# A change to a kernel

A Trainium2 kernel in raw Bass. Each change is traced through the code before it is run; then its result is given, and at the end why.

## The inputs

From the reference program:

~~~python
kernel_name = 'mk_adj_preln_d1_adj_r2_95023a'
_drawn_inputs = setup_inputs
def setup_inputs(seed: int=0):
    np.random.seed(seed)
    _w = jnp.asarray
    def _rec_inputs():
        import jax
        import jax.numpy as jnp
        _gk = jax.random.key(seed)
        x = -1.394e-06 + 0.9999 * jax.random.normal(jax.random.fold_in(_gk, 1), (4096, 256), jnp.float32)
        _a = jax.random.bernoulli(jax.random.fold_in(_gk, 2), 0.000976562, (4096, 4096))
        _a = jnp.logical_or(_a, jnp.swapaxes(_a, -1, -2))
        _a = jnp.logical_or(_a, jnp.eye(4096, dtype=bool))
        adj = _a
        return (x, adj)
    x, adj = _rec_inputs()
    def _L0_gnn_setup():
        import jax, jax.numpy as jnp
        import numpy as np
        import math
        N = 4096
        D_IN = 256
        LOCAL_D = 256
        GLOBAL_D = 256
        key = jax.random.key(seed)
        ks = jax.random.split(key, 16)
        s = 1.0 / math.sqrt(D_IN)
        adj = jax.random.bernoulli(ks[0], 0.01, (N, N))
        adj = adj | jnp.eye(N, dtype=bool)
        return {'adj_matrix': adj, 'x': jax.random.normal(ks[1], (N, D_IN), jnp.float32), 'masked_x': jax.random.normal(ks[2], (N, D_IN), jnp.float32), 'Wlq': jax.random.normal(ks[3], (D_IN, LOCAL_D), jnp.float32) * s, 'Wlk': jax.random.normal(ks[4], (D_IN, LOCAL_D), jnp.float32) * s, 'Wlv': jax.random.normal(ks[5], (D_IN, D_IN), jnp.float32) * s, 'blv': jax.random.normal(ks[6], (D_IN,), jnp.float32) * 0.01, 'Wgq': jax.random.normal(ks[7], (D_IN, GLOBAL_D), jnp.float32) * s, 'Wgk': jax.random.normal(ks[8], (D_IN, GLOBAL_D), jnp.float32) * s, 'Wgv': jax.random.normal(ks[9], (D_IN, D_IN), jnp.float32) * s, 'bgv': jax.random.normal(ks[10], (D_IN,), jnp.float32) * 0.01, 'Wes': jax.random.normal(ks[11], (D_IN, 1), jnp.float32) * s, 'Wev': jax.random.normal(ks[12], (D_IN, D_IN), jnp.float32) * s, 'bev': jax.random.normal(ks[13], (D_IN,), jnp.float32) * 0.01}
    _L0_gnn_all = _L0_gnn_setup()
    _L0_gnn_in = {k: v for k, v in _L0_gnn_all.items() if k in ('masked_x', 'Wlq', 'Wlk', 'Wlv', 'blv', 'Wgq', 'Wgk', 'Wgv', 'bgv', 'Wes', 'Wev', 'bev')}
    del _L0_gnn_all
    return {'x': x, 'adj': adj, 'L0_gnn_masked_x': _L0_gnn_in['masked_x'], 'L0_gnn_Wlq': _L0_gnn_in['Wlq'], 'L0_gnn_Wlk': _L0_gnn_in['Wlk'], 'L0_gnn_Wlv': _L0_gnn_in['Wlv'], 'L0_gnn_blv': _L0_gnn_in['blv'], 'L0_gnn_Wgq': _L0_gnn_in['Wgq'], 'L0_gnn_Wgk': _L0_gnn_in['Wgk'], 'L0_gnn_Wgv': _L0_gnn_in['Wgv'], 'L0_gnn_bgv': _L0_gnn_in['bgv'], 'L0_gnn_Wes': _L0_gnn_in['Wes'], 'L0_gnn_Wev': _L0_gnn_in['Wev'], 'L0_gnn_bev': _L0_gnn_in['bev']}
def setup_inputs(seed=0):
    import zlib
    import numpy as np
    out = dict(_drawn_inputs(seed))
    spreads = {}
    factors = {'L0_gnn_blv': 8.0,
     'L0_gnn_Wgq': 4.893,
     'L0_gnn_Wgk': 5.133,
     'L0_gnn_Wgv': 2.667,
     'L0_gnn_bgv': 8.0,
     'L0_gnn_bev': 64.0}
    for name, (base, spread) in spreads.items():
        noise = np.random.default_rng([zlib.crc32(name.encode()), seed]).standard_normal(out[name].shape)
        drawn = base * np.exp(spread * noise) if base else spread * noise
        out[name] = jnp.asarray(drawn.astype(out[name].dtype))
    for name, factor in factors.items():
        out[name] = (out[name] * factor).astype(out[name].dtype)
    return out
~~~

## The kernel

This version passes the check below. Parts that the changes do not touch are left out, as marked.

~~~python
from contextlib import ExitStack
import concourse.bass as bass
from concourse import mybir
P = 128
F32, F16, U8, I32 = mybir.dt.float32, mybir.dt.float16, mybir.dt.uint8, mybir.dt.int32
ALU, ACT = mybir.AluOpType, mybir.ActivationFunctionType
AX_X = mybir.AxisListType.X
BLOCK = 512
CPB = BLOCK // P
GROUP = 2 * BLOCK
CPG = GROUP // P
H_SCALE = 2.0 ** 10
Q_TOP = 2.0 ** 12
W_SCALE = 2.0 ** 14
V_SCALE = 2.0 ** 10
LN_P_SCALE = 10.397207708399179
EPS = 1e-5
MASKED = 1e9
TINY = 1e-18
def build(nc, x, adj, mxT, mx, WlqT, WlkT, Wlv, blv, WgqT, WgkT, Wgv, bgv, Wes, Wev, bev, out):
    N, D = x.shape
    T = N // P
    NB = N // BLOCK
    NG = N // GROUP
    DC = D // P
    NP = T // 2
    NPER = NP * NG
    PC = 12
    QH = 3
    LAG_E = 5
    LAG_V = 6
    NS = 5
    NPT = 3
    NBI = 3
    XG = 4
    LAST = 2 * NG * (NP - 1)
    END = LAST - 4
    SCALE = float(D) ** -0.5
# ... lines 39 to 44 left out
    with ExitStack() as ctx:
        def sb(name, shape, dt=F32):
            return ctx.enter_context(nc.sbuf_tensor(name, shape, dt))
        def psum(name, shape, dt=F32):
            return ctx.enter_context(nc.psum_tensor(name, shape, dt))
        def sem(name):
            return ctx.enter_context(nc.semaphore(name))
# ... lines 52 to 69 left out
        p_base = sb("p_base", [P, 2 * GROUP])
        p_hl = p_base[:, :].bitcast(F16).rearrange("p (u a k) -> p u a k", u=2, a=2)
        h32 = p_base[:, :].rearrange("p (g j d) -> p g j d", g=2, j=CPB)
        pT_base = sb("pT_base", [P, NPT * GROUP])
        pT = pT_base[:, :].bitcast(F16).rearrange("p (u a c q) -> p u a c q", u=NPT, a=2, q=P)
        wq_t, wk_t, wgq_t, wgk_t = (
            pT_base[:, i * 2 * D:(i + 1) * 2 * D].rearrange("p (c d) -> p c d", c=DC) for i in range(4))
# ... lines 77 to 130 left out
        w_cl = sb("w_cl", [P, 1])
        w_scale = sb("w_scale", [P, 1])
        w_pow = sb("w_pow", [P, 1])
        v_unit = sb("v_unit", [P, 1])
        rmax = sb("rmax", [P, 2])
        rclamp = sb("rclamp", [P, 2])
        rpow = sb("rpow", [P, 2])
        cq = sb("cq", [P, 2, 2])
        invc = sb("invc", [P, 4, 2])
        big = sb("big", [P, 2, 2, 2])
        gs_es = sb("gs_es", [P, 4, 2, 2])
        ges = sb("ges", [P, 4, 2])
        bmax = sb("bmax", [P, 2, 2, NB])
        mloc = sb("mloc", [P, 2])
        mrow = sb("mrow", [P, 2])
        mtop = sb("mtop", [P, 2])
        negm = sb("negm", [P, 2, 2])
        psums = sb("psums", [P, 2, 2, NG])
        mass = sb("mass", [P, 2, 2, 3])
        den = sb("den", [P, 2])
        rden = sb("rden", [P, 2])
        r_u = sb("r_u", [P, 2])
        w3 = sb("w3", [P, 2, 2])
        wes = sb("wes", [P, 2])
        nrm = sb("nrm", [P, 2])
        ncl = sb("ncl", [P, 2])
        nscale = sb("nscale", [P, 2])
        npow = sb("npow", [P, 2])
        unw = sb("unw", [P, 2])
        mmax = sb("mmax", [P, 2])
        mcl = sb("mcl", [P, 2])
        mscale = sb("mscale", [P, 2])
        mpow = sb("mpow", [P, 2])
        mu = sb("mu", [P, 4, 2, 2])
        rtrue = sb("rtrue", [P, 2])
        cqs = sb("cqs", [P, 2])
        s_x = [sem(f"s_x{i}") for i in range(XG)]
        s_hT = [sem(f"s_hT{i}") for i in range(NB)]
        s_qT = [sem(f"s_qT{i}") for i in range(2)]
        s_pT = [sem(f"s_pT{i}") for i in range(NPT)]
        s_pT_end = [sem(f"s_pT_end{i}") for i in range(2 * NG)]
        s_xm_end, s_r_end, s_e_end, s_rest_end, s_t_end = (
            sem(n) for n in ("s_xm_end", "s_r_end", "s_e_end", "s_rest_end", "s_t_end"))
        s_adj = [sem(f"s_adj{i}") for i in range(2)]
        s_wqk, s_wg, s_wgv, s_wlv, s_wev, s_bc = (
            sem(n) for n in ("s_wqk", "s_wg", "s_wgv", "s_wlv", "s_wev", "s_bc"))
        s_mxq, s_mxq1, s_mxf, s_xm, s_next, s_out = (
            sem(n) for n in ("s_mxq", "s_mxq1", "s_mxf", "s_xm", "s_next", "s_out"))
        s_const = sem("s_const")
        s_bn, s_mv, s_sd, s_rs, s_nb = (sem(n) for n in ("s_bn", "s_mv", "s_sd", "s_rs", "s_nb"))
        s_h, s_hhi, s_hlo = sem("s_h"), sem("s_hhi"), sem("s_hlo")
        s_x0_half, s_tr, s_thi, s_tlo = (sem(n) for n in ("s_x0_half", "s_tr", "s_thi", "s_tlo"))
        s_qfirst, s_cq0, s_qtr, s_qthi, s_qtlo = (sem(n) for n in ("s_qfirst", "s_cq0", "s_qtr", "s_qthi", "s_qtlo"))
        s_mps, s_m = sem("s_mps"), sem("s_m")
        s_wtop, s_wsum, s_wcl, s_wscale, s_vunit, s_whi, s_wlo = (
            sem(n) for n in ("s_wtop", "s_wsum", "s_wcl", "s_wscale", "s_vunit", "s_whi", "s_wlo"))
        s_vp, s_vhi, s_vlo = sem("s_vp"), sem("s_vhi"), sem("s_vlo")
        s_xbar, s_xrow, s_gk, s_gstep, s_gev, s_side, s_sidec, s_ges = (
            sem(n) for n in ("s_xbar", "s_xrow", "s_gk", "s_gstep", "s_gev", "s_side", "s_sidec", "s_ges"))
        s_q, s_rowscale, s_cq, s_invc, s_big, s_gsc = (
            sem(n) for n in ("s_q", "s_rowscale", "s_cq", "s_invc", "s_big", "s_gsc"))
        s_qf, s_qs, s_qhi, s_qlo = (sem(n) for n in ("s_qf", "s_qs", "s_qhi", "s_qlo"))
        s_t1, s_t2, s_t4, s_t3, s_tw = (sem(n) for n in ("s_t1", "s_t2", "s_t4", "s_t3", "s_tw"))
        s_bias = sem("s_bias")
        s_p1, s_p2, s_p3, s_p4, s_p5, s_p6, s_p7 = (sem(f"s_p{i}") for i in range(1, 8))
        s_a11, s_a12, s_a22 = sem("s_a11"), sem("s_a12"), sem("s_a22")
        s_o11, s_o12, s_o21, s_o22 = sem("s_o11"), sem("s_o12"), sem("s_o21"), sem("s_o22")
        s_max, s_negm = sem("s_max"), sem("s_negm")
        s_exp, s_ge, s_phi, s_plo, s_pv = (sem(n) for n in ("s_exp", "s_ge", "s_phi", "s_plo", "s_pv"))
        s_den, s_w, s_e, s_c1, s_c2, s_r, s_fin = (
            sem(n) for n in ("s_den", "s_w", "s_e", "s_c1", "s_c2", "s_r", "s_fin"))
        s_nrm, s_nsum, s_ncl, s_nscale, s_unw, s_mwhi, s_mwlo, s_wvhi, s_wvlo = (
            sem(n) for n in ("s_nrm", "s_nsum", "s_ncl", "s_nscale", "s_unw", "s_mwhi", "s_mwlo", "s_wvhi", "s_wvlo"))
        s_mr, s_mmax, s_mcl, s_mscale, s_mpow, s_mu, s_ms, s_mhi, s_mlo, s_mT = (
            sem(n) for n in ("s_mr", "s_mmax", "s_mcl", "s_mscale", "s_mpow", "s_mu", "s_ms", "s_mhi", "s_mlo", "s_mT"))
        s_wes = sem("s_wes")
        s_ru, s_top = sem("s_ru"), sem("s_top")
        block = ctx.enter_context(nc.Block())
        def plain(g, c, b, hl):
            return hT[:, (2 * g + b) * CPB:(2 * g + b + 1) * CPB, hl * DC + c, :]
        def mixed(g, f, hl):
            return hW[:, g, f, hl]
        A21, A22, A11, A12, S1, S2, S3, S4 = range(8)
        def ring(count, size):
            return 16 * (count // size + 1)
        def wino(p):
            return PC <= p < NPER
        def low_on_dve(u):
            return u // 2 + LAG_E < PC
        V_AT = {2: (0, 1, 2), 3: (3, 4), 4: (5,), 5: (6, 7), 6: (8,), 7: (9, 10), 8: (11,), 9: tuple(range(12, 16))}
        V_OUT_AT = {4: (0, 1, 2), 5: (3, 4), 6: (5, 6, 7), 7: (8,)}
        BIAS_AT = {4: (2, 3), 5: (4,), 6: (5,), 7: (6,)}
        OUT_AT = {5: (2,), 6: (3,), 7: (4,)}
        X_AT = {1: (4, 5), 2: (6,), 3: (7,)}
        Q1_AT = 7
        HALVES = 3
        TP = 2
        WARM = 8
        WARM_2 = 6
        def rows_done(g):
            return g + 1 + min(g + 1, HALVES)
        def keys_ready(k):
            if k < TP:
                return s_tlo, 2 * (k + 1)
            return s_hT[k], 32 if k < HALVES else 16
        def turn_bank(g, i):
            return (ps_v[:, :], ps_w[:, :], ps_q[:, 0], ps_q[:, 1])[2 * g + i]
        def turn_q_bank(t):
            return (ps_u[:, 1, 0:D], ps_x[:, 1, 0:D])[t]
        def turn_keys(g, i, hl):
            k = g * CPB + 2 * i
            return hT[:, k:k + 2, hl * DC:(hl + 1) * DC]
        def q_ready(n):
            return 16 * (n // 2 + n % 2)
        def stat_step(g, i=0):
            return i + 1 if g == 0 else g + 2
        def v_bank(n):
            return (ps_u[:, 1], ps_q[:, 1], ps_q[:, 0])[n % 3]
        def p_rows(u):
            if u < END:
                return p_hl[:, u % 2]
            k = (u - END) % 5
            return p_hl[:, k] if k < 2 else p_more[:, (2 * NPER - 3 + k - 2) % NBI]
        def p_turned(u):
            if u < LAST or u >= LAST + 6:
                return pT[:, u % NPT]
            return pT_more[:, u - LAST]
        def mx_home(n):
            return mx_homes[(n - QH) % 4]
        def scale_steps(n):
            return 3 * min(n, 1) + 3 * min(n, QH) + 5 * max(n - QH, 0)
        def t_rows(n):
            return end_rows[:, 0] if n == NP - 2 else t_sb[:, :, :]
        def turned(u):
            return (s_pT[u % NPT], ring(u, NPT)) if u < LAST else (s_pT_end[u - LAST], 16)
        @block.sync
        def _(sp):
            def load_x(g):
                if g >= XG:
                    sp.wait_ge(s_h, CPB * (g - XG + 1))
                    sp.wait_ge(s_bn, CPB * (g - XG + 1))
                if g == 0:
                    sp.dma_start(xg[:, 0, 0:2], x_groups[0][:, 0:2]).then_inc(s_x0_half, 16)
                    return
                sp.dma_start(xg[:, g % XG], x_groups[g]).then_inc(s_x[g % XG], 16)
            def transpose_h(g):
                if g < HALVES:
                    for i in range(2):
                        sp.wait_ge(s_hlo, 2 * g + i + 1)
                        k = g * CPB + 2 * i
                        sp.dma_start_transpose(hT[:, k:k + 2].rearrange("p k c q -> p (k c) q"),
                                               h_rows[:, k:k + 2].rearrange("p k d -> p (k d)")).then_inc(s_hT[g], 16)
                    return
                sp.wait_ge(s_hhi, rows_done(g))
                sp.wait_ge(s_hlo, rows_done(g))
                sp.dma_start_transpose(
                    hT[:, g * CPB:(g + 1) * CPB].rearrange("p k c q -> p (k c) q"),
                    h_rows[:, g * CPB:(g + 1) * CPB].rearrange("p k d -> p (k d)")).then_inc(s_hT[g], 16)
            def transpose_q(n):
                sp.wait_ge(s_qlo, n)
                if n >= 2:
                    sp.wait_ge(s_p4, NG * (n - 1))
                    sp.wait_ge(s_p7, NG * (n - 1))
                if NG * n >= PC:
                    sp.dma_start_transpose(qT[:, n % 2], q_hl[:, :, :, :].rearrange("p a f d -> p (a f d)")
                                           ).then_inc(s_qT[n % 2], 16)
                else:
                    sp.dma_start_transpose(qT[:, n % 2, 0:8],
                                           q_hl[:, :, :, :].rearrange("p a f d -> p (a f d)")[:, 0:8 * P]
                                           ).then_inc(s_qT[n % 2], 16)
            def transpose_p(u):
                sp.wait_ge(s_plo, u + 1)
                if u >= LAST + 6:
                    sp.wait_ge(s_pv, LAST - 1)
                elif u >= LAST:
                    sp.wait_ge(s_p4, NPER)
                elif u >= NPT:
                    sp.wait_ge(s_pv, u - NPT + 1)
                elif u == 1:
                    sp.wait_ge(s_gstep, 1)
                sp.dma_start_transpose(p_turned(u).rearrange("p a c q -> p (a c) q"),
                                       p_rows(u).rearrange("p a k -> p (a k)")).then_inc(turned(u)[0], 16)
            def load_adj(p):
                if p >= 2:
                    sp.wait_ge(s_bias, 2 * (p - 1))
                n, g = p // NG, p % NG
                sp.dma_start(adj8[:, p % 2], adj_pairs[n][:, :, g * GROUP:(g + 1) * GROUP]).then_inc(s_adj[p % 2], 16)
            def load_mxT_q(n):
                if n == 1:
                    sp.dma_start(mxT_f[:, :, :, :], mxT_pairs[n]).then_inc(s_mxq1, 16)
                    return
                if n >= 2:
                    sp.wait_ge(s_q, n)
                    sp.wait_ge(s_side, 1)
                sp.dma_start(mxT_q[:, :, :, :], mxT_pairs[n]).then_inc(s_mxq, 16)
            def load_mxT_f(n):
                sp.wait_ge(s_side, 1)
                if n >= 1:
                    sp.wait_ge(s_e, n)
                sp.dma_start(mxT_f[:, :, :, :], mxT_pairs[n]).then_inc(s_mxf, 16)
            def load_mx(n):
                sp.wait_ge(s_qlo, n - 1)
                sp.dma_start(mx_rows, mx_pairs[n]).then_inc(s_mr, 16)
            def transpose_mx(n):
                sp.wait_ge(s_mlo, n - QH + 1)
                if n == QH:
                    sp.wait_ge(s_q, QH)
                elif n == QH + 1:
                    sp.wait_ge(s_t4, NG)
                elif n == QH + 2:
                    sp.wait_ge(s_t3, NG)
                elif n == QH + 3:
                    sp.wait_ge(s_e, QH)
                else:
                    sp.wait_ge(s_e, n - 3)
                sp.dma_start_transpose(mx_home(n).rearrange("p t a c q -> p (t a c) q"),
                                       mx_hl.rearrange("p t a d -> p (t a d)")).then_inc(s_mT, 16)
            def load_rows(n):
                if n == NP - 2:
                    sp.wait_ge(s_qlo, NP - 1)
                    sp.dma_start(next_rows[:, 0], x_pairs[n]).then_inc(s_next, 16)
                    sp.dma_start(next_rows[:, 1], mx_pairs[n]).then_inc(s_next, 16)
                    return
# ... lines 354 to 358 left out
            def store(n):
                sp.wait_ge(s_fin, n + 1)
                sp.dma_start(out_pairs[n], t_rows(n)).then_inc(s_out, 16)
            def cols(w):
                return w.rearrange("(c p) d -> p c d", p=P)
# ... lines 364 to 430 left out
        def _(pool):
# ... lines 432 to 456 left out
            def forms(out_ap, a, b, op):
                if step[0]:
                    pool.wait_ge(s_tw, step[0])
                nc.gpsimd.tensor_tensor(out_ap, a, b, op).then_inc(s_tw, 1)
                step[0] += 1
            def split(src, hi, lo, done):
                pool.wait_ge(s_tw, step[0])
                nc.gpsimd.tensor_copy(hi, src).then_inc(s_tw, 1)
                step[0] += 1
                pool.wait_ge(s_tw, step[0])
                nc.gpsimd.tensor_tensor(lo, src, hi, ALU.subtract).then_inc(done, 1)
            def keys_t1(g):
                for b in (2 * g, 2 * g + 1):
                    pool.wait_ge(*keys_ready(b))
                if g:
                    pool.wait_ge(s_t4, g)
                forms(twv[:, 0], plain(g, 0, 1, 0), plain(g, 0, 1, 1), ALU.add)
                forms(twv[:, 0], twv[:, 0], plain(g, 0, 0, 0), ALU.subtract)
                forms(twv[:, 0], twv[:, 0], plain(g, 0, 0, 1), ALU.subtract)
                split(tw[:, 0], mixed(g, 0, 0), mixed(g, 0, 1), s_t1)
            def keys_t2(g):
                forms(twv[:, 1], plain(g, 1, 1, 0), plain(g, 1, 1, 1), ALU.add)
                forms(twv[:, 1], twv[:, 1], twv[:, 0], ALU.subtract)
                split(tw[:, 1], mixed(g, 1, 0), mixed(g, 1, 1), s_t2)
            def keys_t4(g):
                pool.wait_ge(s_t1, g + 1)
                pool.wait_ge(s_t2, g + 1)
                forms(twv[:, 0], plain(g, 1, 0, 0), twv[:, 1], ALU.subtract)
                forms(twv[:, 0], twv[:, 0], plain(g, 1, 0, 1), ALU.add)
                split(tw[:, 0], mixed(g, 2, 0), mixed(g, 2, 1), s_t4)
            def keys_t3(g):
                if g == 0:
                    pool.wait_ge(s_t4, NG)
                else:
                    pool.wait_ge(s_t3, g)
                pool.wait_ge(s_p3, PC - NG + g + 1)
                pool.wait_ge(s_p7, PC - NG + g + 1)
                forms(twv[:, 0], plain(g, 1, 1, 0), plain(g, 1, 1, 1), ALU.add)
                forms(twv[:, 0], twv[:, 0], plain(g, 0, 1, 0), ALU.subtract)
                forms(twv[:, 0], twv[:, 0], plain(g, 0, 1, 1), ALU.subtract)
                split(twv[:, 0], plain(g, 0, 1, 0), plain(g, 0, 1, 1), s_t3)
            def q_sums(n):
                pool.wait_ge(s_qf, 2 * n + 3)
                m = n - PC // NG
                nc.gpsimd.tensor_tensor(f32q[:, S1], f32q[:, A21], f32q[:, A22], ALU.add).then_inc(s_qs, 1)
                nc.gpsimd.tensor_tensor(f32q[:, S3], f32q[:, A11], f32q[:, A21], ALU.subtract).then_inc(s_qs, 1)
                pool.wait_ge(s_qs, 4 * m + 1)
                nc.gpsimd.tensor_tensor(f32q[:, S2], f32q[:, S1], f32q[:, A11], ALU.subtract).then_inc(s_qs, 1)
                pool.wait_ge(s_qs, 4 * m + 3)
                nc.gpsimd.tensor_tensor(f32q[:, S4], f32q[:, A12], f32q[:, S2], ALU.subtract).then_inc(s_qs, 1)
            def mx_low(n):
                pool.wait_ge(s_mhi, n - QH + 1)
                nc.gpsimd.tensor_tensor(mx_hl[:, :, 1], mx_rows, mx_hl[:, :, 0], ALU.subtract).then_inc(s_mlo, 1)
            def q_low(n):
                pool.wait_ge(s_qhi, n)
                if NG * n >= PC:
                    nc.gpsimd.tensor_tensor(q_hl[:, 1], f32q[:, 1:8], q_hl[:, 0], ALU.subtract).then_inc(s_qlo, 1)
                else:
                    nc.gpsimd.tensor_tensor(q4[:, 1], f32q[:, 0:4], q4[:, 0], ALU.subtract).then_inc(s_qlo, 1)
            q4 = q_hl[:, :, :, :].rearrange("p a f d -> p (a f d)")[:, 0:8 * P].rearrange("p (a f d) -> p a f d", a=2, d=P)
            def p_low(u):
                p = u // 2
                pool.wait_ge(s_phi, u + 1)
                if u and low_on_dve(u - 1):
                    pool.wait_ge(s_plo, u)
                nc.gpsimd.tensor_tensor(p_rows(u)[:, 1], s32[:, p % NS, u % 2], p_rows(u)[:, 0], ALU.subtract
                                        ).then_inc(s_plo, 1)
            def finish(n):
                pool.wait_ge(s_top, n + 1)
                if n == NP - 2:
                    pool.wait_ge(s_next, 32)
                else:
                    pool.wait_ge(s_xm, 32 * (n + 1))
                rows = next_rows if n == NP - 2 else xm
                nc.gpsimd.tensor_tensor(t_rows(n), t_rows(n), rows[:, 0], ALU.add).then_inc(s_fin, 1)
            def mask_bias_first(u):
                pool.wait_ge(s_bias, 1)
                nc.gpsimd.tensor_scalar(bias[:, u].rearrange("p b k -> p (b k)"), adj8[:, 0, u], big[:, 0, 0, u:u + 1],
                                        big[:, 0, 1, u:u + 1], ALU.mult, ALU.add).then_inc(s_bias, 1)
            for g in range(NB):
                h_low(g)
                if g == 2:
                    mask_bias_first(1)
            q_low(1)
            keys_t1(0)
            keys_t2(0)
            keys_t4(0)
            for p in range(4, NPER + LAG_E):
                u = 2 * (p - LAG_E)
                live = 0 <= u < 2 * NPER and not low_on_dve(u)
                n = (p + 2) // NG
                if p % NG == 2 and 2 <= n < NP and NG * n >= PC:
                    q_sums(n)
                if live:
                    p_low(u)
                if p % NG == 2 and 2 <= n < NP:
                    q_low(n)
                if p in (PC - 2, PC - 1):
                    keys_t3(p - PC + 2)
                if p == NPER + 2:
                    finish(NP - 3)
                if live:
                    p_low(u + 1)
                if p % NG == 3 and QH <= (p + 5) // NG < NP:
                    mx_low((p + 5) // NG)
                n = (p - 12) // NG
                if p % NG == 0 and 0 <= n < NP and n != NP - 3:
# ... lines 564 to 576 left out
        def _(act):
# ... lines 578 to 597 left out
            def turn_high(g, i):
                act.wait_ge(s_tr, 2 * g + i + 1)
                nc.scalar.activation(turn_keys(g, i, 0), turn_bank(g, i).rearrange("p (k c q) -> p k c q", k=2, c=DC), ACT.Copy
                                     ).then_inc(s_thi, 1)
            def q_first(t):
                act.wait_ge(*((s_cq, 1) if t else (s_cq0, 1)))
                at = (A11, A21)[t]
                nc.scalar.activation(f32q[:, at:at + 2], ps_q[:, t, 0:D].rearrange("p (c d) -> p c d", c=DC), ACT.Copy,
                                     scale=cq[:, 0, t:t + 1]).then_inc(s_qf, 1)
            def q_turn_high(t):
                act.wait_ge(s_qtr, t + 1)
                at = (A11, A21)[t]
                nc.scalar.activation(qT[:, 0, at:at + 2], turn_q_bank(t).rearrange("p (c q) -> p c q", c=DC),
                                     ACT.Copy).then_inc(s_qthi, 1)
            def q_keep():
                act.wait_ge(s_q, 2)
                nc.scalar.activation(f32q[:, 4:8].rearrange("p (t c) d -> p t c d", t=2)[:, ::-1],
                                     ps_u[:, 0].rearrange("p (t c d) -> p t c d", t=2, c=DC), ACT.Copy
                                     ).then_inc(s_qf, 1)
            def v_high(n):
                act.wait_ge(s_vp, n + 1)
                nc.scalar.activation(v_rows[:, 2 * n:2 * n + 2, 0:D],
                                     v_bank(n).rearrange("p (k d) -> p k d", k=2), ACT.Copy,
                                     scale=V_SCALE / (H_SCALE * W_SCALE)).then_inc(s_vhi, 1)
# ... lines 622 to 630 left out
            def weights_high():
                act.wait_ge(s_nscale, 1)
                act.wait_ge(s_gev, 5)
                nc.scalar.activation(m_hl[:, 0], mge[:, :, :], ACT.Copy, scale=nscale[:, 0:1]).then_inc(s_mwhi, 1)
            def wev_high():
                act.wait_ge(s_mwlo, 1)
                act.wait_ge(s_q, QH)
                nc.scalar.activation(wev_hl[:, 0], wev_sb[:, :, :], ACT.Copy, scale=nscale[:, 1:2]).then_inc(s_wvhi, 1)
            def mx_high(n):
                act.wait_ge(s_mscale, n - QH + 1)
                act.wait_ge(s_qT[(n - 1) % 2], q_ready(n - 1))
                for t in range(2):
                    nc.scalar.activation(mx_rows[:, t], mx_rows[:, t], ACT.Copy, scale=mscale[:, t:t + 1]).then_inc(s_ms, 1)
                act.wait_ge(s_ms, 2 * (n - QH + 1))
                nc.scalar.activation(mx_hl[:, :, 0], mx_rows, ACT.Copy).then_inc(s_mhi, 1)
# ... lines 646 to 653 left out
                    nc.scalar.activation(q4[:, 0], f32q[:, 0:4], ACT.Copy).then_inc(s_qhi, 1)
            q4 = q_hl[:, :, :, :].rearrange("p a f d -> p (a f d)")[:, 0:8 * P].rearrange("p (a f d) -> p a f d", a=2, d=P)
            def mask_bias(u):
                p, t = u // 2, u % 2
                n = p // NG
                if t == 0:
                    act.wait_ge(s_adj[p % 2], ring(p, 2))
                    act.wait_ge(s_big, 2 * n + 2)
                if u == 2:
                    act.wait_ge(s_bias, 2)
                if u >= NBI:
                    v = u - NBI
                    if v % 2 == 0:
                        act.wait_ge(s_o11, v // 2 + 1)
                        act.wait_ge(s_o12, v // 2 + 1)
                    else:
                        act.wait_ge(s_o21, v // 2 + 1)
                        act.wait_ge(s_o22, v // 2 + 1)
                nc.scalar.activation(bias[:, u % NBI].rearrange("p b k -> p (b k)"), adj8[:, p % 2, t], ACT.Identity,
                                     bias=big[:, n % 2, 1, t:t + 1], scale=big[:, n % 2, 0, t:t + 1]
                                     ).then_inc(s_bias, 1)
            def exp_unit(u):
                p, t = u // 2, u % 2
                n, g = p // NG, p % NG
                if u % (2 * NG) == 0:
                    act.wait_ge(s_negm, n + 1)
                    if n == 0:
                        act.wait_ge(s_hlo, rows_done(NB - 1))
                    else:
                        act.wait_ge(s_w, n - 1)
                nc.scalar.activation(s32[:, p % NS, t], s32[:, p % NS, t], ACT.Exp, bias=negm[:, n % 2, t:t + 1],
                                     scale=invc[:, n % 4, t:t + 1], accum_out=psums[:, n % 2, t, g:g + 1]
                                     ).then_inc(s_exp, 1)
            def side_exp(n):
                for t in range(2):
                    nc.scalar.activation(mass[:, n % 2, t, 1:3], gs_es[:, n % 4, t], ACT.Exp,
                                         bias=negm[:, n % 2, t:t + 1]).then_inc(s_ge, 1)
            def p_high(u):
                p, t = u // 2, u % 2
                act.wait_ge(s_exp, u + 1)
                if u >= END + 5:
                    act.wait_ge(*turned(u - 5))
                elif u in (END + 2, END + 4):
                    act.wait_ge(s_o21, NPER - 1 + (u - END) // 4)
                    act.wait_ge(s_o22, NPER - 1 + (u - END) // 4)
                elif u == END + 3:
                    act.wait_ge(s_o11, NPER)
                    act.wait_ge(s_o12, NPER)
                elif u >= 2:
                    act.wait_ge(*turned(u - 2))
                nc.scalar.activation(p_rows(u)[:, 0], s32[:, p % NS, t], ACT.Copy).then_inc(s_phi, 1)
            act.dma_start(wk_t, WlkT.rearrange("(c p) d -> p c d", p=P)).then_inc(s_wqk, 16)
            act.dma_start(xg[:, 0, 2:4], x_groups[0][:, 2:4]).then_inc(s_x[0], 16)
            h_deviation(0, 0)
            act.wait_ge(s_mps, 1)
            nc.scalar.activation(m_sb, ps_pro.rearrange("p (c d) -> p c d", c=DC), ACT.Copy,
                                 scale=SCALE).then_inc(s_m, 1)
            h_apply(0, 0)
            h_deviation(0, 1)
            q_first(0)
            h_apply(0, 1)
            q_first(1)
            turn_high(0, 0)
            q_turn_high(0)
            h_deviation(1)
            turn_high(0, 1)
            q_turn_high(1)
            h_apply(1)
            h_deviation(2)
            q_keep()
            turn_high(1, 0)
            turn_high(1, 1)
            h_apply(2, 0)
            h_apply(2, 1)
            act.wait_ge(s_wscale, 1)
            nc.scalar.activation(w_hl[:, 0], wlv_sb, ACT.Copy, scale=w_scale[:, 0:1]).then_inc(s_whi, 1)
            h_deviation(3)
            mask_bias(0)
            h_apply(3)
            h_deviation(4)
            for g in range(4, NB):
                h_apply(g)
                if g == 4:
                    for n in V_OUT_AT[g]:
                        v_high(n)
                if 4 < g < NB - 1:
                    h_deviation(g + 1)
                for u in BIAS_AT.get(g, ()):
                    mask_bias(u)
                if g == 4:
                    h_deviation(g + 1)
# ... lines 745 to 794 left out
        def _(pe):
# ... lines 796 to 804 left out
            def project(n, width):
                if n == 0:
                    pe.wait_ge(s_mxq, 16)
                elif n == 1:
                    pe.wait_ge(s_mxq1, 16)
                elif n == 2:
                    pe.wait_ge(s_mxq, 32)
                else:
# ... lines 813 to 834 left out
            def turn_half(g, i):
                pe.wait_ge(s_h, CPB * g + 2 * i + 2)
                bank = turn_bank(g, i)
                for j in range(2):
                    for c in range(DC):
                        last = nc.tensor.matmul(bank[:, (j * DC + c) * P:(j * DC + c + 1) * P],
                                                h32[:, g % 2, 2 * i + j, c * P:(c + 1) * P], ident, start=True, stop=True)
                last.then_inc(s_tr, 1)
            def turn_q(t):
                pe.wait_ge(s_qf, t + 1)
                at = (A11, A21)[t]
                for c in range(DC):
                    last = nc.tensor.matmul(turn_q_bank(t)[:, c * P:(c + 1) * P], f32q[:, at + c], ident, start=True,
                                            stop=True)
                last.then_inc(s_qtr, 1)
# ... lines 850 to 858 left out
            def q_form(n, f, hl):
                if NG * n >= PC:
                    return qT[:, n % 2, hl * 7 + f - 1]
                return qT[:, n % 2, hl * 4 + f]
            def product(bank, n, g, f, keys, start, stop):
                nc.tensor.matmul(bank, q_form(n, f, 1), keys(0), start=start, stop=False, skip_group_check=True)
                nc.tensor.matmul(bank, q_form(n, f, 0), keys(1), start=False, stop=False, skip_group_check=True)
                return nc.tensor.matmul(bank, q_form(n, f, 0), keys(0), start=False, stop=stop, skip_group_check=True)
            def classic(p, t, b):
                n, g = p // NG, p % NG
                if p == 0 and b == 0:
                    pe.wait_ge(s_qtlo, t + 1)
                elif g == 0 and t == 0 and b == 0:
                    pe.wait_ge(s_qT[n % 2], q_ready(n))
                if n == 0:
# ... lines 874 to 884 left out
            def p1(p):
# ... lines 886 to 888 left out
                if p == PC:
                    pe.wait_ge(s_o22, PC)
                elif p == PC + 1:
                    pe.wait_ge(s_o21, PC)
                else:
                    pe.wait_ge(s_o21, p - 1)
                product(ps_x[:, p % 2], n, g, A11, lambda hl: plain(g, 0, 0, hl), True, False).then_inc(s_p1, 1)
            def p6(p):
                n, g = p // NG, p % NG
                pe.wait_ge(s_a11, p - PC + 1)
                if n == PC // NG:
                    pe.wait_ge(s_t2, g + 1)
                product(ps_x[:, p % 2], n, g, S2, lambda hl: mixed(g, 1, hl), False, False).then_inc(s_p6, 1)
            def p7(p):
                n, g = p // NG, p % NG
                pe.wait_ge(s_a12, p - PC + 1)
                if n == PC // NG:
                    pe.wait_ge(s_t3, g + 1)
                product(ps_x[:, p % 2], n, g, S3, lambda hl: plain(g, 0, 1, hl), False, False).then_inc(s_p7, 1)
            def p4(p):
                n, g = p // NG, p % NG
                pe.wait_ge(s_o22, p + 1)
                if n == PC // NG:
                    pe.wait_ge(s_t4, g + 1)
                product(ps_x[:, p % 2], n, g, A22, lambda hl: mixed(g, 2, hl), False, True).then_inc(s_p4, 1)
            def p5(p):
                n, g = p // NG, p % NG
                pe.wait_ge(s_o12, p)
                if n == PC // NG:
                    pe.wait_ge(s_t1, g + 1)
                product(ps_v[:, :], n, g, S1, lambda hl: mixed(g, 0, hl), True, False).then_inc(s_p5, 1)
            def p3(p):
                n, g = p // NG, p % NG
                pe.wait_ge(s_a22, p - PC + 1)
                product(ps_v[:, :], n, g, S4, lambda hl: plain(g, 1, 1, hl), False, True).then_inc(s_p3, 1)
            def p2(p):
                n, g = p // NG, p % NG
                pe.wait_ge(s_o11, p)
                product(ps_w[:, :], n, g, A12, lambda hl: plain(g, 1, 0, hl), True, True).then_inc(s_p2, 1)
            def p_times_v(p, first, last_one):
                for i in range(first, last_one):
                    j = i % CPG
                    u = 2 * (p - LAG_V) - 1 + i // CPG
                    if u < 0 or u >= 2 * NPER:
                        continue
                    t, n, g = u % 2, u // (2 * NG), u // 2 % NG
                    kc = g * CPG + j
                    if j == 0:
                        pe.wait_ge(*turned(u))
                        if u == LAST + 1:
                            pe.wait_ge(s_o11, NPER)
                        if n == 0:
                            pe.wait_ge(s_vlo, (g + 1) * CPG // 2)
                        if g == 0 and t == 0:
                            if n == 0:
                                pe.wait_ge(s_gev, 5)
                                pe.wait_ge(s_sidec, 2)
                            if n >= 2:
                                pe.wait_ge(s_c1, 2 * (n - 1))
                    acc = ps_u[:, n % 2, t * D:(t + 1) * D]
                    if u >= LAST and t:
                        acc = ps_w[:, 0:D]
                    opens = kc == 0 and (t == 0 or u >= LAST)
                    end = kc == T - 1
                    turn = p_turned(u)
                    nc.tensor.matmul(acc, turn[:, 0, j], v_rows[:, kc, 0:D], start=opens, stop=False,
                                     skip_group_check=True)
                    nc.tensor.matmul(acc, turn[:, 0, j], v_rows[:, kc, D:2 * D], start=False, stop=False,
                                     skip_group_check=True)
                    done = nc.tensor.matmul(acc, turn[:, 1, j], v_rows[:, kc, 0:D], start=False, stop=end,
                                            skip_group_check=True)
                    if j == CPG - 1:
                        done.then_inc(s_pv, 1)
            def es_values(n):
                if n < QH:
                    pe.wait_ge(s_mxf, 16 * (n + 1))
                if n == QH:
                    pe.wait_ge(s_wvlo, 1)
                if n == 0:
                    pe.wait_ge(s_wev, 16)
                if n + 3 < NP:
                    pe.wait_ge(s_qf, 2 * (n + 4) + 1)
                if n >= 1:
                    pe.wait_ge(s_c2, 2 * n)
                if n >= QH:
                    split_product(n, wev_hl, D).then_inc(s_e, 1)
                    return
                for t in range(2):
                    for c in range(DC):
                        last = nc.tensor.matmul(ps_q[:, t, 0:D], mxT_f[:, t, c], wev_sb[:, c], start=c == 0,
                                                stop=c == DC - 1)
# ... lines 980 to 1022 left out
            def weight_product(left, right):
                for ic in range(DC):
                    for c in range(DC):
                        last = nc.tensor.matmul(ps_pro[:, ic * D:(ic + 1) * D], left[:, c, ic * P:(ic + 1) * P],
                                                right[:, c], start=c == 0, stop=c == DC - 1)
                last.then_inc(s_mps, 1)
            def keep_busy(count):
                for _ in range(count):
                    nc.tensor.matmul(ps_w[:, 0:P], ones32[:, :], ones32[:, :], start=True, stop=True)
# ... lines 1032 to 1128 left out
        def _(dve):
# ... lines 1130 to 1152 left out
            def turn_low(g, i):
                dve.wait_ge(s_thi, 2 * g + i + 1)
                nc.vector.tensor_tensor(turn_keys(g, i, 1), turn_bank(g, i).rearrange("p (k c q) -> p k c q", k=2, c=DC),
                                        turn_keys(g, i, 0), ALU.subtract).then_inc(s_tlo, 1)
# ... lines 1157 to 1170 left out
            def q_turn_low(t):
                dve.wait_ge(s_qthi, t + 1)
                at = (A11, A21)[t]
                nc.vector.tensor_tensor(qT[:, 0, 4 + at:6 + at], turn_q_bank(t).rearrange("p (c q) -> p c q", c=DC),
                                        qT[:, 0, at:at + 2], ALU.subtract).then_inc(s_qtlo, 1)
            def q_rows(n):
# ... lines 1177 to 1184 left out
                if n >= QH:
                    dve.wait_ge(s_mu, n - QH + 1)
                    nc.vector.tensor_tensor(gs_es[:, n % 4], ps_q[:, :, D:D + 2],
                                            mu[:, n % 4, :, 0:1].broadcast_to([P, 2, 2]), ALU.mult).then_inc(s_gsc, 1)
                elif n == 2:
                    nc.vector.tensor_copy(gs_es[:, n % 4], ps_q[:, :, D:D + 2]).then_inc(s_gsc, 1)
                else:
# ... lines 1192 to 1219 left out
            def weight_tops():
                dve.wait_ge(s_gev, 4)
                dve.wait_ge(s_wgv, 32)
                nc.vector.tensor_reduce(nrm[:, 0:1], mge[:, :, :].rearrange("p c d -> p (c d)"), AX_X, ALU.max,
                                        apply_absolute_value=True).then_inc(s_nrm, 1)
                dve.wait_ge(s_wev, 16)
                nc.vector.tensor_reduce(nrm[:, 1:2], wev_sb[:, :, :].rearrange("p c d -> p (c d)"), AX_X, ALU.max,
                                        apply_absolute_value=True).then_inc(s_nrm, 1)
# ... lines 1228 to 1237 left out
            def weights_low():
                dve.wait_ge(s_mwhi, 1)
                nc.vector.scalar_tensor_tensor(m_hl[:, 1], mge[:, :, :], nscale[:, 0:1], m_hl[:, 0], ALU.mult, ALU.subtract
                                               ).then_inc(s_mwlo, 1)
            def wev_low():
                dve.wait_ge(s_wvhi, 1)
                nc.vector.scalar_tensor_tensor(wev_hl[:, 1], wev_sb[:, :, :], nscale[:, 1:2], wev_hl[:, 0], ALU.mult,
                                               ALU.subtract).then_inc(s_wvlo, 1)
# ... lines 1246 to 1262 left out
            def side_top(n):
                dve.wait_ge(s_gsc, n + 1)
                nc.vector.tensor_tensor(ges[:, n % 4], gs_es[:, n % 4, :, 0], gs_es[:, n % 4, :, 1], ALU.max
                                        ).then_inc(s_ges, 1)
            def out_block(p, t, b, bank, done):
# ... lines 1268 to 1270 left out
                if p >= NS:
                    dve.wait_ge(s_plo, 2 * (p - NS) + t + 1)
                nc.vector.tensor_tensor_reduce(
                    out=s32[:, p % NS, t, b * BLOCK:(b + 1) * BLOCK], in0=bank, in1=bias[:, u % NBI, b], scale=1.0,
                    scalar=-3.0e38, op0=ALU.add, op1=ALU.max, accum_out=bmax[:, n % 2, t, 2 * g + b:2 * g + b + 1]
                    ).then_inc(done, 1)
            def out11(p):
                dve.wait_ge(s_p2, p + 1)
                if wino(p):
                    dve.wait_ge(s_a11, p - PC + 1)
                out_block(p, 0, 0, ps_w[:, :], s_o11)
            def out12(p):
                dve.wait_ge(s_p3, p + 1)
                if wino(p):
                    dve.wait_ge(s_a12, p - PC + 1)
                out_block(p, 0, 1, ps_v[:, :], s_o12)
            def out21(p):
                dve.wait_ge(s_p4, p + 1)
                out_block(p, 1, 0, ps_x[:, p % 2 if wino(p) else 1], s_o21)
            def out22(p):
                dve.wait_ge(s_p7, p + 1)
                if wino(p):
                    dve.wait_ge(s_a22, p - PC + 1)
                out_block(p, 1, 1, ps_x[:, p % 2 if wino(p) else 0], s_o22)
            def add11(p):
                dve.wait_ge(s_p1, p - PC + 1)
                dve.wait_ge(s_bias, 2 * p + 1)
                at = bias[:, (2 * p) % NBI, 0]
                nc.vector.tensor_tensor(at, ps_x[:, p % 2], at, ALU.add).then_inc(s_a11, 1)
            def add12(p):
                dve.wait_ge(s_p6, p - PC + 1)
                dve.wait_ge(s_bias, 2 * p + 1)
                at = bias[:, (2 * p) % NBI, 1]
                nc.vector.tensor_tensor(at, ps_x[:, p % 2], at, ALU.add).then_inc(s_a12, 1)
            def add22(p):
                dve.wait_ge(s_p5, p - PC + 1)
                dve.wait_ge(s_bias, 2 * p + 2)
                at = bias[:, (2 * p + 1) % NBI, 1]
                nc.vector.tensor_tensor(at, ps_v[:, :], at, ALU.add).then_inc(s_a22, 1)
            def row_max(n):
                for done in (s_o11, s_o12, s_o21, s_o22):
                    dve.wait_ge(done, NG * (n + 1))
                dve.wait_ge(s_invc, n + 1)
                dve.wait_ge(s_ges, n + 1)
                nc.vector.tensor_reduce(mloc[:, :], bmax[:, n % 2], AX_X, ALU.max).then_inc(s_max, 1)
                dve.wait_ge(s_max, 3 * n + 1)
                nc.vector.tensor_tensor(mrow[:, :], mloc[:, :], invc[:, n % 4], ALU.mult).then_inc(s_max, 1)
                dve.wait_ge(s_max, 3 * n + 2)
                nc.vector.tensor_tensor(mtop[:, :], mrow[:, :], ges[:, n % 4], ALU.max).then_inc(s_max, 1)
                dve.wait_ge(s_max, 3 * n + 3)
                nc.vector.tensor_scalar(negm[:, n % 2], mtop[:, :], -1.0, LN_P_SCALE, ALU.mult, ALU.add
                                        ).then_inc(s_negm, 1)
            def p_low(u):
                p = u // 2
                dve.wait_ge(s_phi, u + 1)
                nc.vector.tensor_tensor(p_hl[:, u % 2, 1], s32[:, p % NS, u % 2], p_hl[:, u % 2, 0], ALU.subtract
                                        ).then_inc(s_plo, 1)
            def weights(n):
                dve.wait_ge(s_exp, 2 * NG * (n + 1))
                dve.wait_ge(s_ge, 2 * (n + 1))
                if n >= 1:
                    dve.wait_ge(s_c2, 2 * n)
                    dve.wait_ge(s_c1, 2 * n)
                nc.vector.tensor_reduce(mass[:, n % 2, :, 0], psums[:, n % 2], AX_X, ALU.add).then_inc(s_den, 1)
                dve.wait_ge(s_den, 3 * n + 1)
                nc.vector.tensor_reduce(den[:, :], mass[:, n % 2], AX_X, ALU.add).then_inc(s_den, 1)
                dve.wait_ge(s_den, 3 * n + 2)
                nc.vector.reciprocal(rden[:, :], den[:, :]).then_inc(s_den, 1)
                dve.wait_ge(s_den, 3 * n + 3)
                if n == 0:
                    dve.wait_ge(s_vunit, 1)
                nc.vector.tensor_scalar(r_u[:, :], rden[:, :], v_unit[:, 0:1], None, ALU.mult).then_inc(s_ru, 1)
                nc.vector.tensor_tensor(w3[:, :, :], mass[:, n % 2, :, 1:3],
                                        rden[:, :].rearrange("p (t a) -> p t a", a=1).broadcast_to([P, 2, 2]), ALU.mult
                                        ).then_inc(s_w, 1)
                if n >= QH:
                    dve.wait_ge(s_w, n + 1)
                    nc.vector.tensor_tensor(wes[:, :], w3[:, :, 1], mu[:, n % 4, :, 1], ALU.mult).then_inc(s_wes, 1)
            def side_rows(n, t):
                if n >= 1:
                    dve.wait_ge(s_c1, 2 * n)
                dve.wait_ge(s_w, n + 1)
                if n == 0:
                    dve.wait_ge(s_gev, 7)
                nc.vector.scalar_tensor_tensor(r12[:, t], gv_b[:, :], w3[:, t, 0:1], blv_b[:, :], ALU.mult, ALU.add
                                               ).then_inc(s_r, 1)
                dve.wait_ge(s_r, 4 * n + 2 * t + 1)
                nc.vector.scalar_tensor_tensor(r12[:, t], bev_b[:, :], w3[:, t, 1:2], r12[:, t], ALU.mult, ALU.add
                                               ).then_inc(s_r, 1)
            def local_rows(n):
                dve.wait_ge(s_pv, 2 * NG * (n + 1))
                dve.wait_ge(s_ru, n + 1)
                if n == NP - 2:
                    dve.wait_ge(s_plo, LAST)
                elif n >= 1:
                    dve.wait_ge(s_out, 16 * n)
                for t in range(2):
# ... lines 1368 to 1379 left out
            def row_top(n):
                dve.wait_ge(s_c1, 2 * n + 2)
                if n == NP - 2:
                    dve.wait_ge(s_next, 32)
                else:
                    dve.wait_ge(s_xm, 32 * (n + 1))
                rows = next_rows if n == NP - 2 else xm
                nc.vector.tensor_tensor(t_rows(n), t_rows(n), rows[:, 1], ALU.max).then_inc(s_top, 1)
            def v_low(n):
                dve.wait_ge(s_vhi, n + 1)
                nc.vector.scalar_tensor_tensor(
                    v_rows[:, 2 * n:2 * n + 2, D:2 * D], v_bank(n).rearrange("p (k d) -> p k d", k=2),
                    V_SCALE / (H_SCALE * W_SCALE), v_rows[:, 2 * n:2 * n + 2, 0:D], ALU.mult, ALU.subtract
                    ).then_inc(s_vlo, 1)
            def w_tops():
                dve.wait_ge(s_wlv, 16)
                nc.vector.tensor_reduce(w_top[:, :], wlv_sb.rearrange("p c d -> p (c d)"), AX_X, ALU.max,
                                        apply_absolute_value=True).then_inc(s_wtop, 1)
            def w_scales():
                dve.wait_ge(s_wsum, 1)
                nc.vector.tensor_scalar(w_cl[:, :], ps_norm, TINY, 2.0 ** -13, ALU.max, ALU.mult).then_inc(s_wcl, 1)
                dve.wait_ge(s_wcl, 1)
                nc.vector.tensor_scalar(w_scale[:, :].bitcast(I32), w_cl[:, :].bitcast(I32), 0x7F800000, 0x7F800000,
                                        ALU.bitwise_and, ALU.bitwise_xor).then_inc(s_wscale, 1)
                nc.vector.tensor_scalar(w_pow[:, :].bitcast(I32), w_cl[:, :].bitcast(I32), 0x7F800000, None,
                                        ALU.bitwise_and).then_inc(s_wcl, 1)
            def w_low():
                dve.wait_ge(s_whi, 1)
                nc.vector.scalar_tensor_tensor(w_hl[:, 1], wlv_sb, w_scale[:, 0:1], w_hl[:, 0], ALU.mult, ALU.subtract
                                               ).then_inc(s_wlo, 1)
                dve.wait_ge(s_wcl, 2)
                nc.vector.tensor_scalar(v_unit[:, :], w_pow[:, :], W_SCALE / 2 / V_SCALE, None, ALU.mult
                                        ).then_inc(s_vunit, 1)
            def out_pair(k):
                if k % 2 == 0:
                    out11(k // 2)
                    out21(k // 2)
                else:
                    out12(k // 2)
                    out22(k // 2)
# ... lines 1420 to 1609 left out
            for t in range(2):
                dve.wait_ge(s_pv, LAST + 2 * NG - 1 + t)
                dve.wait_ge(s_ru, NP)
                dve.wait_ge(s_rest_end, 2)
# ... lines 1614 to 1618 left out
def kernel(x, adj, L0_gnn_masked_x, L0_gnn_Wlq, L0_gnn_Wlk, L0_gnn_Wlv, L0_gnn_blv, L0_gnn_Wgq, L0_gnn_Wgk,
# ... lines 1620 to 1624 left out
    N, D = mx.shape
# ... lines 1626 to 1644 left out
    args = [nc.dram_tensor(name, a.shape, mybir.dt.from_np(a.dtype), kind="ExternalInput").ap()
            for name, a in arrays.items()]
    args.append(nc.dram_tensor("out", (N, D), F32, kind="ExternalOutput").ap())
# ... lines 1648 to 1650 left out
~~~

## The check

Each version is built for the chip and then run in the instruction-level simulator with its race detector on. The run must end, and the outputs must be finite and agree with the reference within bounds. A version can fail by a data race, a semaphore race, a deadlock, NaN or inf, wrong values, a read of memory that it has not written, or a refusal by the build. The simulator fills memory that was never written with NaN and refuses most reads of bytes that still belong to an earlier tile.

## Change 1, to the kernel above

~~~diff
--- before.py
+++ after.py
@@ -169,6 +169,7 @@
         s_qT = [sem(f"s_qT{i}") for i in range(2)]
         s_pT = [sem(f"s_pT{i}") for i in range(NPT)]
         s_pT_end = [sem(f"s_pT_end{i}") for i in range(2 * NG)]
+        s_pT_low = [sem(f"s_pT_low{i}") for i in range(NPT)]
         s_xm_end, s_r_end, s_e_end, s_rest_end, s_t_end = (
             sem(n) for n in ("s_xm_end", "s_r_end", "s_e_end", "s_rest_end", "s_t_end"))
         s_adj = [sem(f"s_adj{i}") for i in range(2)]
@@ -263,6 +264,8 @@
             return end_rows[:, 0] if n == NP - 2 else t_sb[:, :, :]
         def turned(u):
             return (s_pT[u % NPT], ring(u, NPT)) if u < LAST else (s_pT_end[u - LAST], 16)
+        def turned_low(u):
+            return s_pT_low[u % NPT], ring(u, NPT)
         @block.sync
         def _(sp):
             def load_x(g):
@@ -299,7 +302,7 @@
                                            q_hl[:, :, :, :].rearrange("p a f d -> p (a f d)")[:, 0:8 * P]
                                            ).then_inc(s_qT[n % 2], 16)
             def transpose_p(u):
-                sp.wait_ge(s_plo, u + 1)
+                sp.wait_ge(*((s_plo, u + 1) if u >= LAST else (s_phi, u + 1)))
                 if u >= LAST + 6:
                     sp.wait_ge(s_pv, LAST - 1)
                 elif u >= LAST:
@@ -308,8 +311,13 @@
                     sp.wait_ge(s_pv, u - NPT + 1)
                 elif u == 1:
                     sp.wait_ge(s_gstep, 1)
-                sp.dma_start_transpose(p_turned(u).rearrange("p a c q -> p (a c) q"),
-                                       p_rows(u).rearrange("p a k -> p (a k)")).then_inc(turned(u)[0], 16)
+                if u >= LAST:
+                    sp.dma_start_transpose(p_turned(u).rearrange("p a c q -> p (a c) q"),
+                                           p_rows(u).rearrange("p a k -> p (a k)")).then_inc(turned(u)[0], 16)
+                    return
+                sp.dma_start_transpose(p_turned(u)[:, 0], p_rows(u)[:, 0]).then_inc(turned(u)[0], 16)
+                sp.wait_ge(s_plo, u + 1)
+                sp.dma_start_transpose(p_turned(u)[:, 1], p_rows(u)[:, 1]).then_inc(turned_low(u)[0], 16)
             def load_adj(p):
                 if p >= 2:
                     sp.wait_ge(s_bias, 2 * (p - 1))
@@ -519,6 +527,10 @@
                 pool.wait_ge(s_phi, u + 1)
                 if u and low_on_dve(u - 1):
                     pool.wait_ge(s_plo, u)
+                if END + 5 <= u < LAST + 5:
+                    pool.wait_ge(*turned_low(u - 5))
+                elif 2 <= u < END + 2:
+                    pool.wait_ge(*turned_low(u - 2))
                 nc.gpsimd.tensor_tensor(p_rows(u)[:, 1], s32[:, p % NS, u % 2], p_rows(u)[:, 0], ALU.subtract
                                         ).then_inc(s_plo, 1)
             def finish(n):
@@ -935,6 +947,8 @@
                     kc = g * CPG + j
                     if j == 0:
                         pe.wait_ge(*turned(u))
+                        if u < LAST:
+                            pe.wait_ge(*turned_low(u))
                         if u == LAST + 1:
                             pe.wait_ge(s_o11, NPER)
                         if n == 0:
@@ -1323,6 +1337,8 @@
             def p_low(u):
                 p = u // 2
                 dve.wait_ge(s_phi, u + 1)
+                if u >= 2:
+                    dve.wait_ge(*turned_low(u - 2))
                 nc.vector.tensor_tensor(p_hl[:, u % 2, 1], s32[:, p % NS, u % 2], p_hl[:, u % 2, 0], ALU.subtract
                                         ).then_inc(s_plo, 1)
             def weights(n):
~~~

### Trace

1. The diff, hunk by hunk.
- Hunk 1: three new semaphores `s_pT_low[0..2]`.
- Hunk 2: `turned_low(u)` returns `s_pT_low[u % 3]` with count `16 * (u // 3 + 1)`.
- Hunk 3: the first wait of `transpose_p` becomes `s_phi >= u + 1` for `u < LAST`.
- Hunk 4: for `u < LAST` the transpose splits in two. The high half increments `turned(u)`; after `s_plo >= u + 1` the low half increments `turned_low(u)`. It touches `p_hl`, `p_more`, `pT`.
- Hunk 5: pool `p_low` waits on `turned_low(u - 5)` or `turned_low(u - 2)`.
- Hunk 6: PE `p_times_v` also waits on `turned_low(u)` for `u < LAST`.
- Hunk 7: DVE `p_low` waits on `turned_low(u - 2)`.

2. Constants. N = 4096, T = 32, NG = 4, NP = 16, NPER = 64, so u runs 0..127. LAST = 2·4·15 = 120, END = 116. `low_on_dve(u)` holds for `u // 2 < 7`, that is u = 0..13. The engine main loops that place the calls are left out, as are `h_low`, `out_block`'s head, `project` and `split_product`.

3. Shapes. `p_rows(u)[:, 0]` is [128, 1024] fp16 and `p_turned(u)[:, 0]` is [128, 8, 128] fp16. This is the same 2-D source, 3-D destination form as the old call ([128, 2048] to [128, 16, 128]) at half width. Are the halves legal? The Trainium skill, "DMA: Bandwidth & Descriptors", asks for an HWDGE queue, a 2-byte dtype, an SBUF destination, partitions a multiple of 16 and 32-byte alignment. SP issues both halves, and the low half starts 1024·2 = 2048 bytes in on each side, a multiple of 32. Old chunk `(a c)` came from source columns `a·1024 + c·128`, which the split reproduces. Both halves belong to the SP stream, so no second transposing stream appears. The declarations of `p_more` and `pT_more` are left out; `p_more[:, i][:, 0]` is already an operand in `p_high`.

4. Semaphore count. By name: s_x 4, s_hT 8, s_qT 2, s_pT 3, s_pT_end 8, five `_end`, s_adj 2 give 32. The following lines add 6, 6, 1, 5, 3, 4, 5, 2, 7, 3, 8, 6, 4, 5, 1, 7, 3, 4, 2, 5, 7, 9, 10, 1, 2 = 116. The total is 148, now 151, against 256 in hardware; how many the builder reserves is not printed. No SBUF or PSUM is added.

5. Counts on `s_pT_low`. One DMA per u < 120, 40 per semaphore, top value 640, as on `s_pT`. u = 0 gives slot 0, 16; u = 3 gives slot 0, 32; u = 119 gives slot 2, 640. Can a wait be met by another DMA's increments? Low transpose u + 3 is issued after `sp.wait_ge(s_pv, u + 1)`, and that PE increment follows `pe.wait_ge(*turned_low(u))`. Only one DMA per semaphore is in flight. For u + 3 ≤ 119 this branch always applies. Waiters ask only for indices below 120: pool gives u − 2 ≤ 115 and u − 5 in 116..119, PE u ≤ 119, DVE u − 2 ≤ 11.

6. Source reads. The high DMA reads bytes written by ACT `p_high(u)`, whose instruction increments `s_phi`; the wait `s_phi >= u + 1` covers it. The low DMA waits `s_plo >= u + 1` as the old single DMA did.

7. Destination overwrite. `pT[:, u % 3]` for 3 ≤ u < 120 is guarded by `s_pv >= u − 2` before both halves. For u = 0, 1, 2 `pT_base` still aliases weights: `wq_t`, `wk_t` fill slot 0 (columns 0..1023), `wgq_t`, `wgk_t` slot 1. The high DMA has lost the `s_plo` wait. Did that wait carry an ordering `s_phi` lacks? For u = 1 the explicit `sp.wait_ge(s_gstep, 1)` still precedes it. For u = 0 the readers of slot 0 are the `weight_product` behind `s_mps`, and `act.wait_ge(s_mps, 1)` sits in ACT's prologue ahead of `p_high(0)`. Further, `exp_unit(0)` waits `s_negm >= 1`, which follows DVE's `row_max(0)`, so DVE's history to that point is inside `s_phi >= 1`. Whether a second `weight_product` reads slot 1 after `s_gstep` reaches 1 is in left-out lines; the high half of slot 1 is `wgq_t`, and DVE work between `row_max(0)` and `p_low(1)` is the only ordering dropped. Slot 2 (columns 2048..3071) has no printed alias. For u = 126, 127 (slots 0, 1) `s_pv >= 119` covers users 117 and 118, including their low halves through hunk 6.

8. Overwrite of the high source rows. Slot of u: `u % 2` below 116. From 116, k = (u − 116) % 5: 116→`p_hl[0]`, 117→`p_hl[1]`, 118..120→`p_more`, 121→`p_hl[0]`, 122→`p_hl[1]`, 123..125→`p_more`, 126, 127→`p_hl`. `p_high(u)` waits `turned(u − 2)` for u ≤ 117 and `turned(u − 5)` for u ≥ 121. For u ≤ 117 and u = 121..124 that now proves only that the high DMA finished. The high half has a second reader: `p_low(u − 2)` reads `p_rows(u − 2)[:, 0]` as its subtrahend.

9. Is `p_low(u − 2)` ordered before `p_high(u)`? In the old code the transpose waited `s_plo >= u − 1` before issue, so `turned(u − 2)` implied that `p_low(u − 2)` had completed. Now the high DMA of u − 2 is issued after `s_phi >= u − 1` and the `s_pv` wait only; `sp.wait_ge(s_plo, u − 1)` comes after it in SP's stream. Take u = 2: `p_high(2)` waits `s_exp >= 3` and `s_pT[0] >= 16`, then writes `p_hl[:, 0, 0]`. DVE `p_low(0)` waits `s_phi >= 1` and reads `p_hl[:, 0, 0]`. The DMA behind `s_pT[0]` waited only `s_phi >= 1`.

10. Another path is tested. `exp_unit(2)` has waits only when `u % 8 == 0`, so none. SP's chain for u = 5: the high DMA of 3 follows `s_plo >= 3` from `transpose_p(2)` and `s_pv >= 1`, which covers `p_low(2)` and earlier, not `p_low(3)`, whose slot 1 `p_high(5)` overwrites. In steady state the pool runs `p_low`: for u = 62, `p_high(62)` waits `s_pT[0] >= 336` (u − 2 = 60), whose DMA knows `s_plo >= 60`, while `p_low(60)` brings it to 61. ACT's other waits (`s_o11` and the like in `mask_bias`) reach `s_plo` through `out_block` only at 2(p − 5) + t + 1; for that to reach 61 needs p = 35, t = 0, the period's own output, possible at some points of the left-out order but not shown, and `mask_bias` lags it by three units. No printed wait puts `s_plo` or `turned_low` on ACT. The same gap holds for u = 121..124 against `p_low(116..119)`. This is an unordered read on DVE or GpSimd against a write on ACT.

11. Low source rows. `p_low(u)` overwrites the low half read by the low DMA of u − 2 or u − 5; hunks 5 and 7 cover u = 2..117 and 121..124. For 118..120 the slots are fresh `p_more`; for 125..127 the earlier transposes are whole and reached through `s_phi`.

12. Deadlock. `p_low(u)` waits on low DMA u − 2, which needs `s_plo >= u − 1` and `s_pv >= u − 4`. The old `p_high(u)` needed the same transpose, and `p_low(u)` needed `p_high(u)`, so the new waits lie within the old dependency graph. SP blocks on the same waits plus `s_phi >= u + 1`, which the old `s_plo` wait already implied.

13. Weighing. Shapes, counts and the low-half guards close, and no cycle is added. The one fault found is in steps 9 and 10: `p_high(u)` rewrites the high half of `p_hl` with no printed order after `p_low(u − 2)` reads it, first at u = 2 against DVE, then on most units against GpSimd. A left-out wait could hide it early on, hardly everywhere. The forecast is a data race reported by the detector.

Verdict before the run: it fails with a data race (chance of passing: 6 in 100).

### Result

The version failed with a data race.

~~~text
RaceCondition: Single-core race (core 0)
WRITE(p_base) without proper synchronization with prior op READ(p_base) which is DVE instruction #196, but this WRITE is only synchronized with DVE instructions through #194.
Prior Instruction I-9649 : DVE TensorTensor wait:S[s_phi]>=2 out=[dt.float16@p_base_set+3072:[[4096, 128], [1, 1024]]] in=[dt.float32@s32_set+1024:[[10240, 128], [1, 1024]], dt.float16@p_base_set+2048:[[4096, 128], [1, 1024]]] op=AluOpType.subtract  update:S[s_plo]++1
Current Instruction I-2054 : ACT Activation wait:S[s_pT1]>=16 out=[dt.float16@p_base_set+2048:[[4096, 128], [1, 1024]]] in=[dt.float32@s32_set+3072:[[10240, 128], [1, 1024]], 0, 1, 0] func=ActivationFunctionType.Copy  update:S[s_phi]++1
~~~

## Trying a fix

Steps 9 and 10 found it. The message shows u = 3: ACT's `p_high(3)`, behind `s_pT1` >= 16, rewrites `p_base` from 2048 while DVE #196, `p_low(1)` behind `s_phi` >= 2, reads it. ACT needs `s_plo` in both reuse branches, `u - 2` and `u - 5`.

~~~diff
--- before.py
+++ after.py
@@ -706,4 +706,5 @@
                 if u >= END + 5:
                     act.wait_ge(*turned(u - 5))
+                    act.wait_ge(s_plo, u - 4)
                 elif u in (END + 2, END + 4):
                     act.wait_ge(s_o21, NPER - 1 + (u - END) // 4)
@@ -714,4 +715,5 @@
                 elif u >= 2:
                     act.wait_ge(*turned(u - 2))
+                    act.wait_ge(s_plo, u - 1)
                 nc.scalar.activation(p_rows(u)[:, 0], s32[:, p % NS, t], ACT.Copy).then_inc(s_phi, 1)
             act.dma_start(wk_t, WlkT.rearrange("(c p) d -> p c d", p=P)).then_inc(s_wqk, 16)
~~~

`p_low(v)` brings `s_plo` to v + 1, so the counts u - 1 and u - 4 cover the last reader of each reused high half. The old whole transpose already carried this order to ACT, so no cycle is added, and later increments follow the counted ones. Slots 118 to 120 had no earlier `p_low` reader. The remaining risk is an order that left-out lines took from the old `s_plo` wait, likely only around the weights in `pT_base`. Chance of passing: 87 in 100.

The patched version passed the check.

The pass confirms that the two waits restore the order that the detector found missing; it does not show each alone to be needed, and the patched version was not run on a chip. This cures the fault. For u = 125 to 127 the `s_plo` wait is redundant, because those earlier transposes are whole. For u = 121 and 122 it is redundant too, because `p_high(120)` waits for `s_o21` >= 64, and `out21(63)` waited for `s_plo` >= 118. In the `u - 5` branch it adds order only for u = 123 and 124. ACT's next high copy into the same slot waits for the low subtraction again; the split transposes stay. The forecast's remark on the `pT_base` weights was a guess at left-out lines.

## Why change 1 failed

The rule comes from the code and from the Trainium skill, "Trainium Architecture — The Big Picture": engines are ordered only by semaphores, and unsynchronised access to one memory is a real hazard. Before the change, `sp.wait_ge(s_plo, u + 1)` stood ahead of the whole transpose, so its completion also ordered ACT behind the subtraction. A chip could therefore compute a wrong low half (not run).

The trace in hindsight. Step 9 decided it, finding that `turned(u - 2)` no longer implies `p_low(u - 2)`, and it holds; step 10 rightly found no other printed path for the early units. Its last gap is too wide: for u = 121 and 122, `s_o21` >= 64 in `p_high(120)` already orders ACT after `p_low(116)` and `p_low(117)` through `out_block`'s wait for `s_plo` >= 118. Only u = 123 and 124 have no printed order there. Step 13's "first at u = 2 against DVE" does not match the message, which reports u = 3; why u = 2 was not reported first rests on the left-out loop order. Steps 3, 7 and 10 rested partly on left-out lines. The patched version keeps the split and the weakened first wait, so the build accepts the half-width transposes and the three added semaphores, and step 7's doubt on slot 1 raised no race in the simulator.

To carry over. When a wait is moved from before a DMA to after it, list every consumer of that DMA's completion semaphore and check which readers of the reused buffer it was ordered behind only through the moved wait; before it overwrites the buffer, the consumer must be ordered after each such reader by some other path, and one wait may cover several readers.
